# A change to a kernel

A Trainium2 kernel in Tile. Each change is traced through the code before it is run; then its result is given, and at the end why.

## The inputs

From the reference program:

~~~python
kernel_name = 'mk_conv_seq_d4_conv_nhwc256_015a15'
~~~

The reference program's inputs, by name, type and shape:

~~~text
x: float32 [4, 64, 256, 256]
L0_conv_z: float32 [1, 256, 33]
L0_conv_Xw1: float32 [33, 64]
L0_conv_Xb1: float32 [64]
L0_conv_Xw2: float32 [64, 64]
L0_conv_Xb2: float32 [64]
L0_conv_Xw3: float32 [64, 64]
L0_conv_Xb3: float32 [64]
L0_conv_Xwo: float32 [64, 64]
L0_conv_Xfreq: float32 [1, 64]
L0_conv_Yw1: float32 [33, 64]
L0_conv_Yb1: float32 [64]
L0_conv_Yw2: float32 [64, 64]
L0_conv_Yb2: float32 [64]
L0_conv_Yw3: float32 [64, 64]
L0_conv_Yb3: float32 [64]
L0_conv_Ywo: float32 [64, 64]
L0_conv_Yfreq: float32 [1, 64]
L0_conv_bias: float32 [64]
L1_conv_z: float32 [1, 256, 33]
L1_conv_Xw1: float32 [33, 64]
L1_conv_Xb1: float32 [64]
L1_conv_Xw2: float32 [64, 64]
L1_conv_Xb2: float32 [64]
L1_conv_Xw3: float32 [64, 64]
L1_conv_Xb3: float32 [64]
L1_conv_Xwo: float32 [64, 64]
L1_conv_Xfreq: float32 [1, 64]
L1_conv_Yw1: float32 [33, 64]
L1_conv_Yb1: float32 [64]
L1_conv_Yw2: float32 [64, 64]
L1_conv_Yb2: float32 [64]
L1_conv_Yw3: float32 [64, 64]
L1_conv_Yb3: float32 [64]
L1_conv_Ywo: float32 [64, 64]
L1_conv_Yfreq: float32 [1, 64]
L1_conv_bias: float32 [64]
L2_conv_v: float32 [2, 1, 1, 256, 256]
L2_conv_conv_w: float32 [2, 64, 64]
L2_conv_tau: float32 [2, 1, 1, 256, 256]
L3_conv_z: float32 [1, 256, 33]
L3_conv_Xw1: float32 [33, 64]
L3_conv_Xb1: float32 [64]
L3_conv_Xw2: float32 [64, 64]
L3_conv_Xb2: float32 [64]
L3_conv_Xw3: float32 [64, 64]
L3_conv_Xb3: float32 [64]
L3_conv_Xwo: float32 [64, 64]
L3_conv_Xfreq: float32 [1, 64]
L3_conv_Yw1: float32 [33, 64]
L3_conv_Yb1: float32 [64]
L3_conv_Yw2: float32 [64, 64]
L3_conv_Yb2: float32 [64]
L3_conv_Yw3: float32 [64, 64]
L3_conv_Yb3: float32 [64]
L3_conv_Ywo: float32 [64, 64]
L3_conv_Yfreq: float32 [1, 64]
L3_conv_bias: float32 [64]
~~~

## The kernel

This version passes the check below.

~~~python
import math
import numpy as np
import concourse.bass as bass
import concourse.tile as tile
from concourse import mybir
from concourse._compat import with_exitstack
F32 = mybir.dt.float32
F32R = mybir.dt.float32r
AF = mybir.ActivationFunctionType
ALU = mybir.AluOpType
PSUM = bass.MemoryType.PSUM
DRAM = bass.MemoryType.DRAM
B, C, S, EMB, ORD = 4, 64, 256, 33, 64
P = 128
ROW = S + P
INV_2PI = float(np.float32(1.0 / (2.0 * math.pi)))
MAGIC = float(1.5 * 2.0**23)
C1 = 6.28125
C2 = 2028.0 / 2.0**20
C3 = float(np.float32(2.0 * math.pi - C1 - C2))
PI_IN = float(np.nextafter(np.float32(math.pi), np.float32(0)))
def ap(t, offset, dims):
    return bass.AP(tensor=t.tensor, offset=t.offset + offset, ap=dims)
@with_exitstack
def conv_seq_kernel(ctx, tc, x, fz, fw, bias, decay, haar, haar_row, factors, vt, taut, wmix, out):
    nc = tc.nc
    const = ctx.enter_context(tc.tile_pool(name="const", bufs=1))
    dram = ctx.enter_context(tc.tile_pool(name="dram", bufs=1, space=DRAM))
    hbt = const.tile([P, P], F32, name="hbt")
    hb = const.tile([P, P], F32R, name="hb")
    hrow = const.tile([P, 3, P], F32, name="hrow")
    nc.sync.dma_start(hbt, haar[0])
    nc.sync.dma_start(hrow, haar_row)
    hs, hsinv, ident = hrow[:, 0, :], hrow[:, 1, :], hrow[:, 2, :]
    wb = const.tile([P, 2, P], F32, name="wb")
    nc.vector.memset(wb, 0.0)
    for r in range(2):
        nc.sync.dma_start(wb[r * C : (r + 1) * C, r, :], wmix)
    vsb = const.tile([P, S // 4, 16], F32, name="vsb")
    tsb = const.tile([P, S // 4, 16], F32, name="tsb")
    nc.scalar.dma_start(vsb, vt)
    nc.scalar.dma_start(tsb, taut)
    bsb = const.tile([P, 3, C], F32, name="bsb")
    nc.sync.dma_start(bsb, ap(bias, 0, [[0, P], [C, 3], [1, C]]))
    pads = [dram.tile([C, 2, ROW], F32, name=f"pad{layer}") for layer in range(3)]
    with tc.tile_pool(name="filt", bufs=2) as fp, tc.tile_pool(name="fps", bufs=4, space=PSUM) as fps:
        signs = fp.tile([P, P], F32, name="signs", bufs=1)
        nc.sync.dma_start(signs, haar[1])
        nc.scalar.copy(hb, signs)
        fac = fp.tile([P, 2, S // 4, 16], F32, name="fac", bufs=1)
        nc.scalar.dma_start(fac, ap(factors, 0, [[0, P], [16 * S // 4, 2], [16, S // 4], [1, 16]]))
        dsb = fp.tile([C, S], F32, name="dsb", bufs=1)
        nc.sync.dma_start(dsb, decay)
        zs, ws = [], []
        for layer in range(3):
            z = fp.tile([EMB, S + 2 * ORD], F32, name=f"z{layer}", tag="z", bufs=3)
            nc.sync.dma_start(z, fz[layer])
            w = fp.tile([ORD, 2, 3 * ORD + 4], F32, name=f"w{layer}", tag="w", bufs=3)
            nc.sync.dma_start(w, fw[layer])
            zs.append(z)
            ws.append(w)
        cur = {}
        both = [(layer, axis) for layer in range(3) for axis in range(2)]
        for step in range(3):
            for layer, axis in both:
                z, w = zs[layer], ws[layer]
                ps = fps.tile([ORD, S], F32, name=f"fp{step}_{layer}_{axis}", tag="fps")
                if step == 0:
                    nc.tensor.matmul(ps, z[:, S + axis * ORD : S + (axis + 1) * ORD], z[:, :S], start=True, stop=True)
                else:
                    nc.tensor.matmul(
                        ps, w[:, axis, (step - 1) * ORD : step * ORD], cur[layer, axis], start=True, stop=True
                    )
                par = 3 * ORD
                u = fp.tile([ORD, S], F32, name=f"u{step}_{layer}_{axis}", tag="u", bufs=3)
                nc.vector.tensor_scalar(
                    u, ps, w[:, axis, par + step : par + step + 1], w[:, axis, par + 3 : par + 4], ALU.add, ALU.mult
                )
                k = fp.tile([ORD, S], F32, name=f"k{step}_{layer}_{axis}", tag="k", bufs=3)
                nc.vector.tensor_scalar(k, u, INV_2PI, MAGIC, ALU.mult, ALU.add)
                nc.vector.tensor_scalar(k, k, -MAGIC, None, ALU.add)
                for c in (C1, C2, C3):
                    nc.vector.scalar_tensor_tensor(u, k, -c, u, ALU.mult, ALU.add)
                nc.vector.tensor_scalar(u, u, PI_IN, -PI_IN, ALU.min, ALU.max)
                h = fp.tile([ORD, S], F32, name=f"h{step}_{layer}_{axis}", tag="h", bufs=12)
                nc.scalar.activation(h, u, AF.Sin)
                cur[layer, axis] = h
        for layer, axis in both:
            w = ws[layer]
            ps = fps.tile([C, S], F32, name=f"fo_{layer}_{axis}", tag="fps")
            nc.tensor.matmul(ps, w[:, axis, 2 * ORD : 3 * ORD], cur[layer, axis], start=True, stop=True)
            f = fp.tile([C, ROW], F32, name=f"f_{layer}_{axis}", tag="f")
            nc.vector.memset(f[:, S:], 0.0)
            nc.vector.scalar_tensor_tensor(
                f[:, :S], ps, 1.0 / (2 * S) if axis == 0 else 1.0, dsb, ALU.mult, ALU.mult
            )
            nc.sync.dma_start(pads[layer][:, axis, :], f)
        nc.vector.tensor_mul(vsb, vsb, fac[:, 0])
        nc.vector.tensor_mul(tsb, tsb, fac[:, 1])
    zpool = ctx.enter_context(tc.tile_pool(name="zpool", bufs=1))
    tp = ctx.enter_context(tc.tile_pool(name="toep", bufs=6))
    io = ctx.enter_context(tc.tile_pool(name="io", bufs=2))
    mx = ctx.enter_context(tc.tile_pool(name="mx", bufs=2))
    psm = ctx.enter_context(tc.tile_pool(name="psm", bufs=4, space=PSUM))
    psx = ctx.enter_context(tc.tile_pool(name="psx", bufs=2, space=PSUM))
    z = zpool.tile([P, 2, S, C], F32, name="z")
    keep = [dram.tile([C, P, 2, 2, P], F32, name=f"keep{b}") for b in range(B)]
    late = dram.tile([C, P, 2, S], F32, name="late")
    def toeplitz(layer, c, name):
        t = tp.tile([P, 2, S], F32, name=name, tag="toep")
        nc.sync.dma_start(t, ap(pads[layer], c * 2 * ROW, [[1, P], [ROW, 2], [1, S]]))
        return t
    def bank(name):
        return psm.tile([P, 2, S], F32, name=name, tag="mm")
    def contract(ps, src, t):
        for m in range(2):
            nc.tensor.matmul(ps[:, m, :], src[:, 0, m * P : (m + 1) * P], t[:, ::-1], start=True, stop=False)
            nc.tensor.matmul(ps[:, m, P:], src[:, 1, m * P : (m + 1) * P], t[:, : P - 1 : -1], start=False, stop=True)
    def first(b, st, key, layer, new):
        def run(c):
            s = st[c]
            ps = bank(f"p{new}_{b}_{c}")
            contract(ps, s[key], s[layer][:, 0, :])
            a = io.tile([P, 2, S], F32, name=f"{new}_{b}_{c}", tag="mid")
            nc.scalar.copy(a, ps)
            s[new] = a
        return run
    def second(b, st, key, layer, res, new, tag, ahead=None):
        def run(c):
            s = st[c]
            if ahead is not None:
                s[ahead] = toeplitz(ahead, c, f"t{ahead}_{b}_{c}")
            ps = bank(f"p{new}_{b}_{c}")
            contract(ps, s[key], s[layer][:, 1, :])
            y = io.tile([P, 2, S], F32, name=f"{new}_{b}_{c}", tag=tag, bufs=2 if tag == "res" else 3)
            nc.vector.scalar_tensor_tensor(y, s[res], bsb[:, layer, c : c + 1], ps, ALU.mult, ALU.add)
            s[new] = y
        return run
    def pairs(b, c, y):
        t = io.tile([P, 2, 2, P], F32, name=f"sd_{b}_{c}", tag="sd", bufs=3)
        v = y.rearrange("p k (w e) -> p k w e", e=2)
        nc.vector.tensor_add(t[:, :, 0, :], v[:, :, :, 0], v[:, :, :, 1])
        nc.vector.tensor_sub(t[:, :, 1, :], v[:, :, :, 0], v[:, :, :, 1])
        return t
    def put(b, c, t):
        ps = bank(f"pz_{b}_{c}")
        for m in range(2):
            for k in range(2):
                nc.tensor.matmul(ps[:, m, k * P : (k + 1) * P], t[:, k, m, :], hbt, start=True, stop=True)
        for m in range(2):
            nc.scalar.copy(z[:, m, :, c], ps[:, m, :])
    def butterfly(b, way):
        d = mx.tile([P, 2, C], F32, name=f"bfly{way}_{b}", tag="bfly", bufs=1)
        nc.vector.tensor_sub(d, z[:, :, 0, :], z[:, :, P, :])
        nc.vector.tensor_add(z[:, :, 0, :], z[:, :, 0, :], z[:, :, P, :])
        nc.vector.tensor_copy(z[:, :, P, :], d)
    def convolutions(b, haar):
        st = {}
        def load(c):
            xt = io.tile([P, 2, S], F32, name=f"x_{b}_{c}", tag="in", bufs=6)
            nc.sync.dma_start(xt, x[b, c].rearrange("(k p) w -> p k w", p=P))
            st[c] = {"x": xt, 0: toeplitz(0, c, f"t0_{b}_{c}")}
        def done(c):
            st[c] = pairs(b, c, st[c]["y1"])
            nc.scalar.dma_start(keep[b][c], st[c])
        return [
            load,
            first(b, st, "x", 0, "a0"),
            second(b, st, "a0", 0, "x", "y0", "y", ahead=1),
            first(b, st, "y0", 1, "a1"),
            second(b, st, "a1", 1, "y0", "y1", "res"),
            done,
            (lambda c: put(b, c, st.pop(c))) if haar else st.pop,
        ]
    def forward(b):
        st = {}
        def load(c):
            y = io.tile([P, 2, 2, P], F32, name=f"k_{b}_{c}", tag="in", bufs=6)
            nc.sync.dma_start(y, keep[b][c])
            st[c] = y
        return [load, None, lambda c: put(b, c, st.pop(c))]
    def mixing(b):
        st = {}
        def rows(g):
            if g == 0:
                butterfly(b, "f")
            ps = bank(f"pg_{b}_{g}")
            for q in range(2):
                r = 4 * g + 2 * q
                nc.tensor.matmul(ps[:, q, :P], z[:, 0, r : r + 2, :].rearrange("p r c -> p (r c)"), hs, start=True, stop=True)
                nc.tensor.transpose(ps[:, q, P:], z[:, 1, r : r + 2, :].rearrange("p r c -> p (r c)"), ident)
            f = mx.tile([P, 2, S], F32, name=f"f_{b}_{g}", tag="f")
            nc.scalar.copy(f, ps)
            st[g] = {"f": f}
        def mix(g):
            f = st[g]["f"]
            ps = psx.tile([P, 2, 2, S], F32, name=f"px_{b}_{g}", tag="mix")
            for q in range(2):
                for h in range(2):
                    nc.tensor.matmul(
                        ps[:, h, q, :],
                        f[:, q, h * P : (h + 1) * P],
                        wb.rearrange("p r n -> p (r n)"),
                        start=True,
                        stop=True,
                    )
            f4 = mx.tile([P, 16, C], F32, name=f"f4_{b}_{g}", tag="f4")
            nc.vector.tensor_tensor(
                f4, ps.rearrange("p h q (r i o) -> p (h q r i) o", r=2, i=2), over(vsb, g), ALU.mult
            )
            st[g]["f4"] = f4
        def over(t, g):
            return t[:, g, :].unsqueeze(2).to_broadcast([P, 16, C])
        def shrink(g):
            f4 = st[g]["f4"]
            mag = mx.tile([P, 16, C], F32, name=f"mag_{b}_{g}", tag="mag")
            nc.scalar.activation(mag, f4, AF.Abs)
            nc.scalar.activation(f4, f4, AF.Sign)
            nc.vector.tensor_sub(mag, mag, over(tsb, g))
            st[g]["mag"] = mag
        def signed(g):
            mag = st[g]["mag"]
            nc.vector.scalar_tensor_tensor(mag, mag, 0.0, st[g]["f4"], ALU.max, ALU.mult)
        def add(g):
            parts = st.pop(g)["mag"].rearrange("p (h r i) o -> p h r i o", h=2, i=2)
            nc.vector.tensor_add(z[:, :, 4 * g : 4 * g + 4, :], parts[:, :, :, 0, :], parts[:, :, :, 1, :])
        return [rows, mix, shrink, signed, add]
    def inverse(b, put_off):
        st = {}
        def load(c):
            if c == 0:
                butterfly(b, "i")
            r = io.tile([P, 2, 2, P], F32, name=f"r_{b}_{c}", tag="in", bufs=6)
            nc.sync.dma_start(r, keep[b][c])
            st[c] = {"r": r}
        def fetch(c):
            a = mx.tile([P, 2, S], F32, name=f"zc_{b}_{c}", tag="mag")
            nc.scalar.copy(a, z[:, :, :, c])
            st[c]["z"] = a
        def rows(c):
            a = st[c]["z"]
            ps = psm.tile([P, 2, 2, P], F32, name=f"pw_{b}_{c}", tag="mm")
            for m in range(2):
                nc.tensor.matmul(ps[:, m, 0, :], a[:, 0, m * P : (m + 1) * P], hsinv, start=True, stop=True)
                nc.tensor.transpose(ps[:, m, 1, :], a[:, 1, m * P : (m + 1) * P], ident)
            w = mx.tile([P, 2, 2, 2, P], F32R, name=f"w_{b}_{c}", tag="f4")
            nc.scalar.copy(w[:, 0], ps)
            nc.vector.tensor_tensor(w[:, 1], ps, w[:, 0].bitcast(F32), ALU.subtract)
            st[c]["w"] = w
            if not put_off:
                st[c][2] = toeplitz(2, c, f"t2_{b}_{c}")
        def cols(c):
            ps = psm.tile([P, 2, 2, P], F32, name=f"pu_{b}_{c}", tag="mm")
            flat = "p m e w -> p (m e w)"
            for i in range(2):
                nc.tensor.matmul(
                    ps.rearrange(flat), hb, st[c]["w"][:, i].rearrange(flat), start=(i == 0), stop=(i == 1)
                )
            t = io.tile([P, 2, 2, P], F32, name=f"t_{b}_{c}", tag="res")
            nc.vector.scalar_tensor_tensor(t, st[c]["r"], 0.5, ps, ALU.mult, ALU.add)
            u = io.tile([P, 2, S], F32, name=f"u_{b}_{c}", tag="y", bufs=3)
            v = u.rearrange("p m (w e) -> p m w e", e=2)
            nc.vector.tensor_add(v[:, :, :, 0], t[:, :, 0, :], t[:, :, 1, :])
            nc.vector.tensor_sub(v[:, :, :, 1], t[:, :, 0, :], t[:, :, 1, :])
            st[c]["u"] = u
        if put_off:
            return [load, fetch, rows, cols, lambda c: nc.scalar.dma_start(late[c], st.pop(c)["u"])]
        return [load, fetch, rows, cols, *last(b, st)]
    def last(b, st):
        return [
            first(b, st, "u", 2, "a3"),
            second(b, st, "a3", 2, "u", "y3", "sd"),
            lambda c: nc.scalar.dma_start(out[b, c].rearrange("(k p) w -> p k w", p=P), st.pop(c)["y3"]),
        ]
    def convolution(b):
        st = {}
        def load(c):
            u = io.tile([P, 2, S], F32, name=f"v_{b}_{c}", tag="in", bufs=6)
            nc.sync.dma_start(u, late[c])
            st[c] = {"u": u, 2: toeplitz(2, c, f"t2_{b}_{c}")}
        return [load, *last(b, st)]
    events = []
    def stream(stages, ticks, filler=False):
        for unit, tick in enumerate(ticks):
            for s, stage in enumerate(stages):
                if stage is not None:
                    events.append((tick + s, 0 if filler else -s, len(events), stage, unit))
    def spread(start, length, n):
        return [start + i * (length - 1) // (n - 1) for i in range(n)]
    stream(convolutions(0, True), range(C))
    at = C + 5
    for b in range(B):
        groups = S // 4
        stream(mixing(b), range(at, at + groups))
        if b + 1 < B:
            stream(convolutions(b + 1, False), spread(at - 2, groups + (28 if b == B - 2 else 6), C))
        else:
            stream(convolution(b - 1), spread(at - 2, groups + 7, C))
        at += groups + 5
        stream(inverse(b, put_off=b == B - 2), range(at - 2, at - 2 + C))
        if b + 1 < B:
            stream(forward(b + 1), range(at - 2, at - 2 + C), filler=True)
        at += C
    for _, _, _, stage, unit in sorted(events, key=lambda e: e[:3]):
        stage(unit)
def _haar_order():
    at = np.zeros((2, P), np.int64)
    for q in range(2):
        at[q, 0] = q
        n = 1
        while n < P:
            at[q, n : 2 * n] = 2 * n + q * n + np.arange(n)
            n *= 2
    return at.reshape(-1)
def _haar_local():
    h = np.zeros((P, P))
    h[0] = 1.0 / 16.0
    n = 1
    while n < P:
        length = P // n
        for i in range(n):
            h[n + i, i * length : i * length + length // 2] = length**-0.5
            h[n + i, i * length + length // 2 : (i + 1) * length] = -(length**-0.5)
        n *= 2
    return h.astype(np.float32)
def _decay():
    t = np.linspace(0.0, 1.0, S)
    deltas = np.linspace(math.log(0.01) / 1.5, math.log(0.01) / 0.3, C)
    return np.exp(-t[None, :] * np.abs(deltas)[:, None]).astype(np.float32)[:, ::-1].copy()
def kernel(**inputs):
    import concourse.bacc as _bacc
    from concourse.bass_utils import run_bass_kernel_spmd as _run
    g = {k: np.asarray(v) for k, v in inputs.items()}
    def lay(a):
        return np.ascontiguousarray(a)
    layers = ("L0", "L1", "L3")
    fz, fw = [], []
    for n in layers:
        fz.append(np.concatenate([g[f"{n}_conv_z"][0, ::-1].T, g[f"{n}_conv_Xw1"], g[f"{n}_conv_Yw1"]], axis=1))
        axes = []
        for a in "XY":
            axes.append(
                np.concatenate(
                    [g[f"{n}_conv_{a}{w}"] for w in ("w2", "w3", "wo")]
                    + [g[f"{n}_conv_{a}{v}"].reshape(ORD, 1) for v in ("b1", "b2", "b3", "freq")],
                    axis=1,
                )
            )
        fw.append(np.stack(axes, axis=1))
    at = _haar_order()
    def coefficients(a):
        a = a.reshape(2, S, S)[:, at]
        return lay(a.reshape(2, S // 4, 4, 2, P).transpose(4, 1, 3, 2, 0).reshape(P, S // 4, 16))
    local = _haar_local()
    half = (local * np.where(np.arange(P) == 0, math.sqrt(2.0), 1.0)[:, None]).astype(np.float32)
    scaled = half * np.float32(math.sqrt(0.5))
    rows = np.tile(np.abs(local).max(axis=1), 2).reshape(S // 4, 1, 4, 1)
    factors = np.stack(
        [
            (rows * np.array([1.0, d], np.float32).reshape(2, 1, 1) * np.ones((1, 2))).reshape(S // 4, 16)
            for d in (0.5, math.sqrt(0.5))
        ]
    ).astype(np.float32)
    arrays = {
        "x": lay(g["x"]),
        "fz": lay(np.stack(fz)),
        "fw": lay(np.stack(fw)),
        "bias": lay(np.stack([g[f"{n}_conv_bias"] for n in layers])),
        "decay": _decay(),
        "haar": lay(np.stack([local.T, np.sign(local)])),
        "haar_row": lay(np.stack([scaled.T, scaled, np.eye(P, dtype=np.float32)], axis=1)),
        "factors": lay(factors),
        "vt": coefficients(g["L2_conv_v"]),
        "taut": coefficients(g["L2_conv_tau"]),
        "wmix": lay(g["L2_conv_conv_w"].transpose(2, 0, 1).reshape(C, 2 * C)),
    }
    nc = _bacc.Bacc("TRN2", target_bir_lowering=False, num_devices=1)
    args = [
        nc.dram_tensor(f"in_{n}", a.shape, mybir.dt.from_np(a.dtype), kind="ExternalInput").ap()
        for n, a in arrays.items()
    ]
    args.append(nc.dram_tensor("out_y", (B, C, S, S), F32, kind="ExternalOutput").ap())
    with tile.TileContext(nc) as tc:
        conv_seq_kernel(tc, *args)
    r = _run(nc, [{f"in_{n}": a for n, a in arrays.items()}], core_ids=[0])
    return r.results[0]["out_y"]
~~~

## The check

Each version is built for the chip and then run in the instruction-level simulator with its race detector on. The run must end, and the outputs must be finite and agree with the reference within bounds. A version can fail by a data race, a semaphore race, a deadlock, NaN or inf, wrong values, a read of memory that it has not written, or a refusal by the build. The simulator fills memory that was never written with NaN and refuses most reads of bytes that still belong to an earlier tile. Tile gives a tile its slot at its first write; tiles of one tag take their slots in the order in which the code first writes them, while other ready work may be reordered; a deadlock over slots is found when the kernel is built.

## Change 1, to the kernel above

~~~diff
--- before.py
+++ after.py
@@ -13,6 +13,8 @@
 B, C, S, EMB, ORD = 4, 64, 256, 33, 64
 P = 128
 ROW = S + P
+GT = 8
+BUFS = {"res": 1, "y": 3, "co": 2}
 INV_2PI = float(np.float32(1.0 / (2.0 * math.pi)))
 MAGIC = float(1.5 * 2.0**23)
 C1 = 6.28125
@@ -28,27 +30,27 @@
     dram = ctx.enter_context(tc.tile_pool(name="dram", bufs=1, space=DRAM))
     hbt = const.tile([P, P], F32, name="hbt")
     hb = const.tile([P, P], F32R, name="hb")
-    hrow = const.tile([P, 3, P], F32, name="hrow")
+    hrow = const.tile([P, 2, P], F32, name="hrow")
     nc.sync.dma_start(hbt, haar[0])
     nc.sync.dma_start(hrow, haar_row)
-    hs, hsinv, ident = hrow[:, 0, :], hrow[:, 1, :], hrow[:, 2, :]
+    hsinv, ident = hrow[:, 0, :], hrow[:, 1, :]
     wb = const.tile([P, 2, P], F32, name="wb")
     nc.vector.memset(wb, 0.0)
     for r in range(2):
         nc.sync.dma_start(wb[r * C : (r + 1) * C, r, :], wmix)
-    vsb = const.tile([P, S // 4, 16], F32, name="vsb")
-    tsb = const.tile([P, S // 4, 16], F32, name="tsb")
-    nc.scalar.dma_start(vsb, vt)
-    nc.scalar.dma_start(tsb, taut)
     bsb = const.tile([P, 3, C], F32, name="bsb")
     nc.sync.dma_start(bsb, ap(bias, 0, [[0, P], [C, 3], [1, C]]))
+    scales = dram.tile([S // 4 // GT, P, 2, GT, 16], F32, name="scales")
     pads = [dram.tile([C, 2, ROW], F32, name=f"pad{layer}") for layer in range(3)]
     with tc.tile_pool(name="filt", bufs=2) as fp, tc.tile_pool(name="fps", bufs=4, space=PSUM) as fps:
         signs = fp.tile([P, P], F32, name="signs", bufs=1)
         nc.sync.dma_start(signs, haar[1])
         nc.scalar.copy(hb, signs)
+        vts = fp.tile([P, 2, S // 4, 16], F32, name="vts", bufs=1)
+        nc.scalar.dma_start(vts[:, 0], vt)
+        nc.scalar.dma_start(vts[:, 1], taut)
         fac = fp.tile([P, 2, S // 4, 16], F32, name="fac", bufs=1)
-        nc.scalar.dma_start(fac, ap(factors, 0, [[0, P], [16 * S // 4, 2], [16, S // 4], [1, 16]]))
+        nc.scalar.dma_start(fac, factors)
         dsb = fp.tile([C, S], F32, name="dsb", bufs=1)
         nc.sync.dma_start(dsb, decay)
         zs, ws = [], []
@@ -95,16 +97,21 @@
                 f[:, :S], ps, 1.0 / (2 * S) if axis == 0 else 1.0, dsb, ALU.mult, ALU.mult
             )
             nc.sync.dma_start(pads[layer][:, axis, :], f)
-        nc.vector.tensor_mul(vsb, vsb, fac[:, 0])
-        nc.vector.tensor_mul(tsb, tsb, fac[:, 1])
+        for i in range(2):
+            nc.vector.tensor_mul(vts[:, i], vts[:, i], fac[:, i])
+            nc.sync.dma_start(
+                scales[:, :, i].rearrange("n p g j -> p n (g j)"), vts[:, i].rearrange("p (n g) j -> p n (g j)", g=GT)
+            )
     zpool = ctx.enter_context(tc.tile_pool(name="zpool", bufs=1))
-    tp = ctx.enter_context(tc.tile_pool(name="toep", bufs=6))
+    tp = ctx.enter_context(tc.tile_pool(name="toep", bufs=5))
     io = ctx.enter_context(tc.tile_pool(name="io", bufs=2))
     mx = ctx.enter_context(tc.tile_pool(name="mx", bufs=2))
     psm = ctx.enter_context(tc.tile_pool(name="psm", bufs=4, space=PSUM))
     psx = ctx.enter_context(tc.tile_pool(name="psx", bufs=2, space=PSUM))
     z = zpool.tile([P, 2, S, C], F32, name="z")
+    sd = zpool.tile([P, 8, 2, 2, P], F32, name="sd")
     keep = [dram.tile([C, P, 2, 2, P], F32, name=f"keep{b}") for b in range(B)]
+    coef = [dram.tile([2, C, P, S], F32, name=f"coef{b}") for b in range(B)]
     late = dram.tile([C, P, 2, S], F32, name="late")
     def toeplitz(layer, c, name):
         t = tp.tile([P, 2, S], F32, name=name, tag="toep")
@@ -132,66 +139,80 @@
                 s[ahead] = toeplitz(ahead, c, f"t{ahead}_{b}_{c}")
             ps = bank(f"p{new}_{b}_{c}")
             contract(ps, s[key], s[layer][:, 1, :])
-            y = io.tile([P, 2, S], F32, name=f"{new}_{b}_{c}", tag=tag, bufs=2 if tag == "res" else 3)
+            y = io.tile([P, 2, S], F32, name=f"{new}_{b}_{c}", tag=tag, bufs=BUFS[tag])
             nc.vector.scalar_tensor_tensor(y, s[res], bsb[:, layer, c : c + 1], ps, ALU.mult, ALU.add)
             s[new] = y
         return run
-    def pairs(b, c, y):
-        t = io.tile([P, 2, 2, P], F32, name=f"sd_{b}_{c}", tag="sd", bufs=3)
-        v = y.rearrange("p k (w e) -> p k w e", e=2)
-        nc.vector.tensor_add(t[:, :, 0, :], v[:, :, :, 0], v[:, :, :, 1])
-        nc.vector.tensor_sub(t[:, :, 1, :], v[:, :, :, 0], v[:, :, :, 1])
-        return t
-    def put(b, c, t):
-        ps = bank(f"pz_{b}_{c}")
-        for m in range(2):
-            for k in range(2):
-                nc.tensor.matmul(ps[:, m, k * P : (k + 1) * P], t[:, k, m, :], hbt, start=True, stop=True)
-        for m in range(2):
-            nc.scalar.copy(z[:, m, :, c], ps[:, m, :])
-    def butterfly(b, way):
-        d = mx.tile([P, 2, C], F32, name=f"bfly{way}_{b}", tag="bfly", bufs=1)
-        nc.vector.tensor_sub(d, z[:, :, 0, :], z[:, :, P, :])
-        nc.vector.tensor_add(z[:, :, 0, :], z[:, :, 0, :], z[:, :, P, :])
-        nc.vector.tensor_copy(z[:, :, P, :], d)
-    def convolutions(b, haar):
+    def butterfly(b):
+        d = mx.tile([P, 2, C], F32, name=f"bfly_{b}", tag="mag")
+        nc.vector.tensor_sub(d, z[:, :, 0, :], z[:, :, 1, :])
+        nc.vector.tensor_add(z[:, :, 0, :], z[:, :, 0, :], z[:, :, 1, :])
+        nc.vector.tensor_copy(z[:, :, 1, :], d)
+    events = []
+    def at(tick, place, run, unit):
+        events.append((tick, place, len(events), run, unit))
+    def stream(stages, ticks):
+        for unit, tick in enumerate(ticks):
+            for s, stage in enumerate(stages):
+                if stage is not None:
+                    at(tick + s, -s, stage, unit)
+    def convolutions(b, ticks):
         st = {}
         def load(c):
-            xt = io.tile([P, 2, S], F32, name=f"x_{b}_{c}", tag="in", bufs=6)
+            xt = io.tile([P, 2, S], F32, name=f"x_{b}_{c}", tag="in", bufs=4)
             nc.sync.dma_start(xt, x[b, c].rearrange("(k p) w -> p k w", p=P))
             st[c] = {"x": xt, 0: toeplitz(0, c, f"t0_{b}_{c}")}
-        def done(c):
-            st[c] = pairs(b, c, st[c]["y1"])
-            nc.scalar.dma_start(keep[b][c], st[c])
-        return [
-            load,
-            first(b, st, "x", 0, "a0"),
-            second(b, st, "a0", 0, "x", "y0", "y", ahead=1),
-            first(b, st, "y0", 1, "a1"),
-            second(b, st, "a1", 1, "y0", "y1", "res"),
-            done,
-            (lambda c: put(b, c, st.pop(c))) if haar else st.pop,
-        ]
-    def forward(b):
+        last_second = second(b, st, "a1", 1, "y0", "y1", "res")
+        def pairs(c):
+            last_second(c)
+            v = st.pop(c)["y1"].rearrange("p k (w e) -> p k w e", e=2)
+            t = sd[:, c % 8]
+            nc.vector.tensor_add(t[:, :, 0, :], v[:, :, :, 0], v[:, :, :, 1])
+            nc.vector.tensor_sub(t[:, :, 1, :], v[:, :, :, 0], v[:, :, :, 1])
+            nc.scalar.dma_start(keep[b][c], t)
+        def levels(steps):
+            def run(n):
+                t = sd[:, n % 2 * 4 : n % 2 * 4 + 4]
+                for step in steps:
+                    v = t[:, :, :, 0, :].rearrange("p c k (w e) -> p (c k) w e", e=2 * step)
+                    even, odd = v[:, :, :, 0], v[:, :, :, step]
+                    nc.vector.tensor_sub(odd, even, odd)
+                    nc.vector.scalar_tensor_tensor(even, even, 2.0, odd, ALU.mult, ALU.subtract)
+            return run
+        def down(c):
+            ps = bank(f"pz_{b}_{c}")
+            flat = "p k w -> p (k w)"
+            nc.tensor.matmul(
+                ps.rearrange(flat), hbt, sd[:, c % 8].rearrange("p k e w -> p (k e w)"), start=True, stop=True
+            )
+            t = io.tile([P, 2, S], F32, name=f"co_{b}_{c}", tag="co", bufs=BUFS["co"])
+            nc.scalar.copy(t, ps)
+            nc.sync.dma_start(coef[b][:, c].rearrange("k p w -> p k w"), t)
+        stream(
+            [load, first(b, st, "x", 0, "a0"), second(b, st, "a0", 0, "x", "y0", "y", ahead=1), first(b, st, "y0", 1, "a1"), pairs],
+            ticks,
+        )
+        for n in range(C // 4):
+            end = ticks[4 * n + 3] + 4
+            for s, steps in enumerate([(1,), (2, 4), (8, 16, 32, 64)]):
+                at(end + 1 + s, 1, levels(steps), n)
+            for j in range(4):
+                at(end + 4 + j, 2, down, 4 * n + j)
+        return ticks[-1] + 11
+    def mixing(b, start, n_act):
         st = {}
-        def load(c):
-            y = io.tile([P, 2, 2, P], F32, name=f"k_{b}_{c}", tag="in", bufs=6)
-            nc.sync.dma_start(y, keep[b][c])
-            st[c] = y
-        return [load, None, lambda c: put(b, c, st.pop(c))]
-    def mixing(b):
-        st = {}
-        def rows(g):
-            if g == 0:
-                butterfly(b, "f")
-            ps = bank(f"pg_{b}_{g}")
-            for q in range(2):
-                r = 4 * g + 2 * q
-                nc.tensor.matmul(ps[:, q, :P], z[:, 0, r : r + 2, :].rearrange("p r c -> p (r c)"), hs, start=True, stop=True)
-                nc.tensor.transpose(ps[:, q, P:], z[:, 1, r : r + 2, :].rearrange("p r c -> p (r c)"), ident)
-            f = mx.tile([P, 2, S], F32, name=f"f_{b}_{g}", tag="f")
-            nc.scalar.copy(f, ps)
+        def load(g):
+            f = mx.tile([P, 2, S], F32, name=f"f_{b}_{g}", tag="f", bufs=3)
+            nc.sync.dma_start(f, coef[b].rearrange("k c p w -> (k c) p w")[:, 2 * g : 2 * g + 2])
             st[g] = {"f": f}
+            if g % GT == 0:
+                t = mx.tile([P, 2, GT, 16], F32, name=f"vt_{b}_{g}", tag="vt")
+                nc.sync.dma_start(t, scales[g // GT])
+                st["vt", g // GT] = t
+        def scale(g, i):
+            return st["vt", g // GT][:, i, g % GT, :]
+        def over(g, i, n):
+            return scale(g, i)[:, :n].unsqueeze(2).to_broadcast([P, n, C])
         def mix(g):
             f = st[g]["f"]
             ps = psx.tile([P, 2, 2, S], F32, name=f"px_{b}_{g}", tag="mix")
@@ -204,19 +225,25 @@
                         start=True,
                         stop=True,
                     )
+            if g == 0:
+                one, two = ps[:, :, 0, :P], ps[:, :, 0, P:]
+                d = mx.tile([P, 2, P], F32, name=f"d_{b}", tag="mag")
+                nc.vector.tensor_copy(d, two)
+                nc.vector.tensor_sub(two, one, d)
+                nc.vector.tensor_add(one, one, d)
             f4 = mx.tile([P, 16, C], F32, name=f"f4_{b}_{g}", tag="f4")
-            nc.vector.tensor_tensor(
-                f4, ps.rearrange("p h q (r i o) -> p (h q r i) o", r=2, i=2), over(vsb, g), ALU.mult
-            )
+            px = ps.rearrange("p h q (r i o) -> p (h q r i) o", r=2, i=2)
+            n = 16 - n_act
+            nc.vector.tensor_tensor(f4[:, :n], px[:, :n], over(g, 0, n), ALU.mult)
+            for j in range(n, 16):
+                nc.scalar.mul(f4[:, j], px[:, j], scale(g, 0)[:, j : j + 1])
             st[g]["f4"] = f4
-        def over(t, g):
-            return t[:, g, :].unsqueeze(2).to_broadcast([P, 16, C])
         def shrink(g):
             f4 = st[g]["f4"]
             mag = mx.tile([P, 16, C], F32, name=f"mag_{b}_{g}", tag="mag")
             nc.scalar.activation(mag, f4, AF.Abs)
             nc.scalar.activation(f4, f4, AF.Sign)
-            nc.vector.tensor_sub(mag, mag, over(tsb, g))
+            nc.vector.tensor_sub(mag, mag, over(g, 1, 16))
             st[g]["mag"] = mag
         def signed(g):
             mag = st[g]["mag"]
@@ -224,25 +251,26 @@
         def add(g):
             parts = st.pop(g)["mag"].rearrange("p (h r i) o -> p h r i o", h=2, i=2)
             nc.vector.tensor_add(z[:, :, 4 * g : 4 * g + 4, :], parts[:, :, :, 0, :], parts[:, :, :, 1, :])
-        return [rows, mix, shrink, signed, add]
-    def inverse(b, put_off):
+        for g in range(S // 4):
+            at(start + g - 2, 0, load, g)
+            for s, stage in enumerate([mix, shrink, signed, add]):
+                at(start + g + s, -1 - s, stage, g)
+    def inverse(b, start, put_off):
         st = {}
-        def load(c):
+        def fetch(c):
             if c == 0:
-                butterfly(b, "i")
-            r = io.tile([P, 2, 2, P], F32, name=f"r_{b}_{c}", tag="in", bufs=6)
+                butterfly(b)
+            r = mx.tile([P, 2, 2, P], F32, name=f"r_{b}_{c}", tag="f", bufs=3)
             nc.sync.dma_start(r, keep[b][c])
-            st[c] = {"r": r}
-        def fetch(c):
-            a = mx.tile([P, 2, S], F32, name=f"zc_{b}_{c}", tag="mag")
-            nc.scalar.copy(a, z[:, :, :, c])
-            st[c]["z"] = a
+            a = mx.tile([P, 2, 2, P], F32, name=f"zc_{b}_{c}", tag="mag")
+            nc.scalar.copy(a, z[:, :, :, c].rearrange("p h (i k) -> p h k i", k=2))
+            st[c] = {"r": r, "z": a}
         def rows(c):
             a = st[c]["z"]
             ps = psm.tile([P, 2, 2, P], F32, name=f"pw_{b}_{c}", tag="mm")
             for m in range(2):
-                nc.tensor.matmul(ps[:, m, 0, :], a[:, 0, m * P : (m + 1) * P], hsinv, start=True, stop=True)
-                nc.tensor.transpose(ps[:, m, 1, :], a[:, 1, m * P : (m + 1) * P], ident)
+                nc.tensor.matmul(ps[:, m, 0, :], a[:, 0, m, :], hsinv, start=True, stop=True)
+                nc.tensor.transpose(ps[:, m, 1, :], a[:, 1, m, :], ident)
             w = mx.tile([P, 2, 2, 2, P], F32R, name=f"w_{b}_{c}", tag="f4")
             nc.scalar.copy(w[:, 0], ps)
             nc.vector.tensor_tensor(w[:, 1], ps, w[:, 0].bitcast(F32), ALU.subtract)
@@ -256,62 +284,68 @@
                 nc.tensor.matmul(
                     ps.rearrange(flat), hb, st[c]["w"][:, i].rearrange(flat), start=(i == 0), stop=(i == 1)
                 )
-            t = io.tile([P, 2, 2, P], F32, name=f"t_{b}_{c}", tag="res")
+            t = io.tile([P, 2, 2, P], F32, name=f"t_{b}_{c}", tag="res", bufs=BUFS["res"])
             nc.vector.scalar_tensor_tensor(t, st[c]["r"], 0.5, ps, ALU.mult, ALU.add)
-            u = io.tile([P, 2, S], F32, name=f"u_{b}_{c}", tag="y", bufs=3)
+            u = io.tile([P, 2, S], F32, name=f"u_{b}_{c}", tag="y", bufs=BUFS["y"])
             v = u.rearrange("p m (w e) -> p m w e", e=2)
             nc.vector.tensor_add(v[:, :, :, 0], t[:, :, 0, :], t[:, :, 1, :])
             nc.vector.tensor_sub(v[:, :, :, 1], t[:, :, 0, :], t[:, :, 1, :])
             st[c]["u"] = u
+        stages = [None, fetch, rows, cols]
         if put_off:
-            return [load, fetch, rows, cols, lambda c: nc.scalar.dma_start(late[c], st.pop(c)["u"])]
-        return [load, fetch, rows, cols, *last(b, st)]
+            stages.append(lambda c: nc.scalar.dma_start(late[c], st.pop(c)["u"]))
+        else:
+            stages += last(b, st)
+        stream(stages, range(start - 1, start - 1 + C))
     def last(b, st):
         return [
             first(b, st, "u", 2, "a3"),
-            second(b, st, "a3", 2, "u", "y3", "sd"),
+            second(b, st, "a3", 2, "u", "y3", "co"),
             lambda c: nc.scalar.dma_start(out[b, c].rearrange("(k p) w -> p k w", p=P), st.pop(c)["y3"]),
         ]
-    def convolution(b):
+    def convolution(b, ticks):
         st = {}
         def load(c):
-            u = io.tile([P, 2, S], F32, name=f"v_{b}_{c}", tag="in", bufs=6)
+            u = io.tile([P, 2, S], F32, name=f"v_{b}_{c}", tag="in", bufs=4)
             nc.sync.dma_start(u, late[c])
             st[c] = {"u": u, 2: toeplitz(2, c, f"t2_{b}_{c}")}
-        return [load, *last(b, st)]
-    events = []
-    def stream(stages, ticks, filler=False):
-        for unit, tick in enumerate(ticks):
-            for s, stage in enumerate(stages):
-                if stage is not None:
-                    events.append((tick + s, 0 if filler else -s, len(events), stage, unit))
-    def spread(start, length, n):
-        return [start + i * (length - 1) // (n - 1) for i in range(n)]
-    stream(convolutions(0, True), range(C))
-    at = C + 5
+        stream([load, *last(b, st)], ticks)
+    def spread(begin, end):
+        return [begin + i * (end - begin - 1) // (C - 1) for i in range(C)]
+    groups = S // 4
+    ready = convolutions(0, range(C))
+    ahead = C
+    start = ready + 3
     for b in range(B):
-        groups = S // 4
-        stream(mixing(b), range(at, at + groups))
+        mixing(b, start, 8 if b + 1 < B else 6)
+        end = start + groups + 3
         if b + 1 < B:
-            stream(convolutions(b + 1, False), spread(at - 2, groups + (28 if b == B - 2 else 6), C))
+            stop = end + (30 if b == B - 2 else 2)
+            convolutions(b + 1, spread(ahead, stop))
+            ahead = stop
         else:
-            stream(convolution(b - 1), spread(at - 2, groups + 7, C))
-        at += groups + 5
-        stream(inverse(b, put_off=b == B - 2), range(at - 2, at - 2 + C))
-        if b + 1 < B:
-            stream(forward(b + 1), range(at - 2, at - 2 + C), filler=True)
-        at += C
+            convolution(b - 1, spread(start - 2, end + 2))
+        inverse(b, end, put_off=b == B - 2)
+        start = max(end + C - 3, ahead + 12)
+        ahead = max(ahead, start - 3)
     for _, _, _, stage, unit in sorted(events, key=lambda e: e[:3]):
         stage(unit)
 def _haar_order():
-    at = np.zeros((2, P), np.int64)
+    down = np.zeros((P, 2), np.int64)
     for q in range(2):
-        at[q, 0] = q
+        down[0, q] = q
         n = 1
         while n < P:
-            at[q, n : 2 * n] = 2 * n + q * n + np.arange(n)
+            down[n : 2 * n, q] = 2 * n + q * n + np.arange(n)
             n *= 2
-    return at.reshape(-1)
+    local = np.zeros(P, np.int64)
+    n = 1
+    while n < P:
+        length = P // n
+        local[length // 2 :: length] = n + np.arange(n)
+        n *= 2
+    along = np.concatenate([local, P + np.arange(P)])
+    return down.reshape(-1), along, local
 def _haar_local():
     h = np.zeros((P, P))
     h[0] = 1.0 / 16.0
@@ -347,19 +381,22 @@
                 )
             )
         fw.append(np.stack(axes, axis=1))
-    at = _haar_order()
+    down, along, level = _haar_order()
     def coefficients(a):
-        a = a.reshape(2, S, S)[:, at]
+        a = a.reshape(2, S, S)[:, down][:, :, along]
         return lay(a.reshape(2, S // 4, 4, 2, P).transpose(4, 1, 3, 2, 0).reshape(P, S // 4, 16))
     local = _haar_local()
     half = (local * np.where(np.arange(P) == 0, math.sqrt(2.0), 1.0)[:, None]).astype(np.float32)
-    scaled = half * np.float32(math.sqrt(0.5))
-    rows = np.tile(np.abs(local).max(axis=1), 2).reshape(S // 4, 1, 4, 1)
+    scaled = (half * np.float32(math.sqrt(0.5)))[level]
+    rows = np.repeat(np.abs(local).max(axis=1), 2).reshape(1, S // 4, 1, 4, 1)
     factors = np.stack(
         [
-            (rows * np.array([1.0, d], np.float32).reshape(2, 1, 1) * np.ones((1, 2))).reshape(S // 4, 16)
-            for d in (0.5, math.sqrt(0.5))
-        ]
+            (rows * np.stack([first, np.full(P, second)], axis=1).reshape(P, 1, 2, 1, 1) * np.ones((1, 2))).reshape(
+                P, S // 4, 16
+            )
+            for first, second in ((np.abs(scaled).max(axis=1), 0.5), (np.ones(P), math.sqrt(0.5)))
+        ],
+        axis=1,
     ).astype(np.float32)
     arrays = {
         "x": lay(g["x"]),
@@ -368,7 +405,7 @@
         "bias": lay(np.stack([g[f"{n}_conv_bias"] for n in layers])),
         "decay": _decay(),
         "haar": lay(np.stack([local.T, np.sign(local)])),
-        "haar_row": lay(np.stack([scaled.T, scaled, np.eye(P, dtype=np.float32)], axis=1)),
+        "haar_row": lay(np.stack([scaled, np.eye(P, dtype=np.float32)], axis=1)),
         "factors": lay(factors),
         "vt": coefficients(g["L2_conv_v"]),
         "taut": coefficients(g["L2_conv_tau"]),
~~~

### Trace

1. Hunks in order.
 - Constants: `GT`, `BUFS`; `hrow` drops to two planes and `hs` goes.
 - `vsb`/`tsb` become `vts` in the `filt` pool, spilled to a DRAM tile `scales`; `fac` is read directly.
 - Pools: `toep` 6 to 5 slots; new resident `sd` ring of 8; DRAM `coef`.
 - `second`: slot counts from `BUFS`, with "res" now 1. `butterfly` uses rows 0 and 1 and takes tag "mag".
 - `convolutions`: Haar by lifting in `sd` (`levels`), one matmul in `down`, result to `coef`.
 - `mixing`: `load` from `coef`, a PSUM butterfly at `g == 0`, a split VectorE/ScalarE multiply.
 - `inverse`: `r` takes tag "f", `zc` keeps "mag", `z` rows are interleaved.
 - Tail schedule: new ticks, `start = max(end + C - 3, ahead + 12)`.
 - Host: new orders and factors.

2. SBUF space, in bytes per partition after `filt` closes.
 - Const: hbt 512, hb 512, hrow 1024, wb 1024, bsb 768 = 3840.
 - zpool: z 131072 + sd 16384 = 147456.
 - toep: 5 x 2048 = 10240.
 - io: in 8192, mid 4096, y 6144, res 2048, co 4096 = 24576.
 - mx: f 6144, vt 2048, f4 8192, mag 8192 = 24576.
 - The sum is 210688. The Trainium skill's SBUF page gives about 208 KiB usable, so it fits by about 2,100. PSUM is 4 + 2 x 2 = 8 banks, as before.

3. `scales`: the write view `"n p g j -> p n (g j)"` is [128, 8, 128], matching `vts[:, i]` as `p (n g) j -> p n (g j)`. Both `i` are written before `scales[g // GT]` is read as [128, 2, 8, 16]. Closed.

4. Is the new row order consistent? `coef` is viewed as `(k c) p w`, so `f` has partitions (k, c) and rows 2g+q. `wb` is block diagonal over r = k, so mixed row r sits at 2q+k in its group. `down.reshape(-1)` is index 2p+k, that is 4g+2q+k. The lines agree. `fetch` undoes it with `(i k) -> p h k i`.

5. Operands. At `g == 0`, `tensor_sub(two, one, d)` has one PSUM input and one SBUF input, within the PSUM page's one-PSUM-input limit, and `d` is copied first. ScalarE's `mul` reads a [P, 1] scale and PSUM, writing SBUF. `down` writes 512 fp32, one bank. These close.

6. Is the `sd` ring overwritten early? With unit ticks, `end` = 4n+7, `down(4n)` is at end+4, and `pairs(4n+8)` is at 4n+12 = end+5. Likewise `down(4n+1)` is at end+5 and `pairs(4n+9)` at end+6. Spread ticks only widen this. Closed by `at(end + 4 + j, 2, down, ...)`.

7. Ticks for b = 0. `ready` = 63+11 = 74, `start` = 77, `end` = 77+64+3 = 144. `stop` = 146, so `ahead` = 146. The next `start` = max(144+61, 158) = 205, which is end+61. The inverse stream begins at 143 with `stages = [None, fetch, rows, cols]`, so `fetch(c)` runs at 144+c; `fetch(63)` is at tick 207. Mixing 1 starts `mix(0)` at 205, so the two now overlap. The first `add` for b = 1 is at 208, so program order for `z` itself is right.

8. Do the tags shared across that overlap have enough slots? Take "mag": pool `mx`, `bufs=2`, no override. Users are `zc` (written by `fetch`, last read by `rows`), `d_1`, and mixing's `mag` (written by `shrink`, last read by `add`). Sorting by (tick, place):
 - 205: `rows(60)` place -2 frees zc_60; `fetch(61)` place -1 writes zc_61; `mix(0)` place -1, later in the list, writes and finishes d_1.
 - 206: `rows(61)` frees zc_61; `shrink(0)` place -2 writes mag_0; `fetch(62)` place -1 writes zc_62.
 - 207: `signed(0)` place -3; `rows(62)` place -2 frees zc_62; `shrink(1)` place -2 writes mag_1; then `fetch(63)` place -1 must write zc_63.
 - 208: `add(0)` place -4 would free mag_0.

9. At zc_63 both slots are held by mag_0 and mag_1, since the first-write order within the tag is mag_0, zc_62, mag_1, zc_63. A slot returns only after `add(0)` or `add(1)` has read its `mag`. Can `add(0)` go ahead of `fetch(63)`? It writes `z[:, :, 4 * g : 4 * g + 4, :]`, rows 0 to 3 for every channel. `fetch(63)` reads `nc.scalar.copy(a, z[:, :, :, c]...)`, all rows of channel 63. They overlap in rows 0 to 3 of channel 63, and `fetch(63)` comes first in the code. So `add(0)` must wait for that read. `add(1)` overlaps in rows 4 to 7 in the same way.

10. The cycle: zc_63 waits for a slot from `add(0)` or `add(1)`; both wait for `fetch(63)` to read `z`; that read is the very instruction that writes zc_63. Reordering other ready work cannot help, because mag_1 must take its slot before zc_63 does. Could mag_1 stay unplaced? Then zc_63 would still stand behind it in the tag's order. The cycle is closed on every schedule.

11. Cross-check with the earlier version. There `at += C` followed inverse streams begun at `at - 2`, so the last `fetch` was two ticks before the next `mix`, and no `mag` sat between. The three-tick overlap is new.

12. Remaining tags at the overlap. "f" has three slots: at tick 204, f_1 waits on r_59, freed by `cols(59)`, which needs no later "f" tile. "f4" mixes w_61, f4_1 and w_62; w_61 is freed by `cols(61)`. Neither forms a cycle of its own. "res" with one slot is taken and released inside `pairs` or `cols`.

13. Forecast: layouts, space and operands hold where traced. The two-slot "mag" tag closes a wait cycle at the b = 0 to b = 1 handover, between `fetch(63)` and `add(0)`. The build should find it before any value is computed; it is certain and ranks first.

Verdict before the run: it deadlocks (chance of passing: 4 in 100).

### Result

The version deadlocked.

~~~text
DeadlockException: Deadlock detected!
Tile vt_1_16_11041 (needed by I-11042, InstDMACopy from kernel.py::210) is waiting for a slot of tag 'vt' of pool 'mx' (bufs=2); all of that tag's slots are held by vt_1_0_9881, vt_1_8_10528.
Tile zc_0_63_10192 (needed by I-10193, InstTensorCopy from kernel.py::266) is waiting for a slot of tag 'mag' of pool 'mx' (bufs=2); all of that tag's slots are held by mag_1_0_10081, mag_1_1_10177.
Tile x_2_8_10530 (needed by I-10531, InstDMACopy from kernel.py::163) is waiting for a slot of tag 'in' of pool 'io' (bufs=4); all of that tag's slots are held by x_2_4_10122, x_2_5_10218, x_2_6_10311, x_2_7_10394.
Tile t2_0_63_10272 (needed by I-10273, InstDMACopy from kernel.py::118) is waiting for a slot of tag 'toep' of pool 'toep' (bufs=5); all of that tag's slots are held by t0_2_4_10124, t0_2_5_10220, t1_2_3_10181, t2_0_61_10079, t2_0_62_10175.
Tile a1_2_3_10262 (needed by I-10263, InstTensorCopy from kernel.py::132) is waiting for a slot of tag 'mid' of pool 'io' (bufs=2); all of that tag's slots are held by a0_2_4_10214, a3_0_61_10235.
Tile px_1_5_10445 (needed by I-10446, InstMatmult from kernel.py::221) is waiting for a slot of tag 'mix' of pool 'psx' (bufs=2); all of that tag's slots are held by px_1_3_10287, px_1_4_10370.
Tile f_1_7_10467 (needed by I-10468, InstDMACopy from kernel.py::206) is waiting for a slot of tag 'f' of pool 'mx' (bufs=3); all of that tag's slots are held by f_1_5_10309, f_1_6_10392, r_0_63_10190.
If the tiles on a line above must be live at the same time, raise bufs= for their tag or give some of them another tag.
  line 420, in kernel: with tile.TileContext(nc) as tc:
~~~

## Trying a fix

Steps 7 to 10 found this fault: the message's 'mag' line shows zc_0_63 waiting while mag_1_0 and mag_1_1 hold both slots. The term `end + C - 3` set off the overlap. Mixing must start after `fetch(63)`; a third slot of 4096 bytes exceeds the about 2,100 left.

~~~diff
--- before.py
+++ after.py
@@ -327,5 +327,5 @@
             convolution(b - 1, spread(start - 2, end + 2))
         inverse(b, end, put_off=b == B - 2)
-        start = max(end + C - 3, ahead + 12)
+        start = max(end + C, ahead + 12)
         ahead = max(ahead, start - 3)
     for _, _, _, stage, unit in sorted(events, key=lambda e: e[:3]):
~~~

`fetch(63)` now runs at `end + 63`, one tick before `mix(0)`, so every zc tile precedes the next d and mag. Space is unchanged. The next convolutions move with `start - 3` and still overlap the inverse tail, where "toep", "y", "mid" and "f" briefly ask for more slots than they have. Traced releases need no later tile of their own tag. A hidden wait cycle or wrong values remain the main risks. Chance of passing: 78 in 100.

The patched version passed the check.

The run confirms that no wait cycle and no wrong value is left in the check; the patched version was not run on a chip. The patch cures the fault and gives up the three-tick overlap. "Mixing must start after `fetch(63)`" is too strong: at `end + C - 2` only mag_0 would precede zc_63, so tag "mag" alone forces no cycle there. That value was not tried.

## Why change 1 failed

The rule comes from the code's order plus Tile's slot rule: a tile cannot be placed when all of its tag's slots are held and every holder is released by an instruction that waits for that tile's own writer. Here that wait runs through `z`. The patched start puts every `zc` tile of an inverse before the first "mag" tile of the next mixing, so the cycle is removed.

In the passing kernel the shared two-slot tag was protected by ticks: mixing's `rows(0)` began two ticks after the last `fetch`.

On a chip. The build stops while the instructions are being ordered, so no program exists and nothing reaches a chip.

The trace in hindsight. Steps 7 to 10 decided it: the ticks 205 and 207, the two held "mag" slots, and the `z` overlap that orders `add(0)` after `fetch(63)`.

Step 11 is false in "the last `fetch` was two ticks before the next `mix`". `fetch(63)` was at `at + 62`, the next `rows(0)` at `at + 64` and `mix(0)` at `at + 65`, so the gap to `mix` was three; two is the gap to `rows`. Its conclusion stands.

The pass of the patched version shows that the layouts, space and operands of steps 2 to 6 hold in the check. Step 12 named no second fault, and none showed.

To carry over. When a schedule change makes two stages overlap that share a slot tag, list the tag's first writes in tick and place order, and check that at each new tile that finds all of the tag's slots held at least one holder's release does not wait, directly or through another buffer such as `z`, on the instruction that needs the next slot.
